# Attention phase: separate PSUM banks for the Q, K and V projections, each shared with one group of probability transposes, with reordered engine slots

A Trainium2 kernel in raw Bass, reviewed for correctness before it was run.

## The reference

~~~python
import numpy as np
import jax
import jax.numpy as jnp
def _softmax(x, axis=-1):
    return jax.nn.softmax(x, axis=axis)
def _gelu(x):
    return jax.nn.gelu(x, approximate=True)
def _silu(x):
    return jax.nn.silu(x)
def _sigmoid(x):
    return jax.nn.sigmoid(x)
def _layernorm(x, axis=-1, eps=1e-05):
    m = jnp.mean(x, axis=axis, keepdims=True)
    v = jnp.var(x, axis=axis, keepdims=True)
    return (x - m) / jnp.sqrt(v + eps)
def _scatter_add(tgt, idx, src, axis=0):
    return tgt.at[idx].add(src)
def _segment_sum(src, seg, n):
    return jax.ops.segment_sum(src, seg, n)
kernel_name = 'mk_macaron_d1_jaxref_r8_cac156'
def setup_inputs(seed: int=0):
    np.random.seed(seed)
    _w = jnp.asarray
    def _L0_attn_setup():
        import jax, jax.numpy as jnp
        import numpy as np
        B, M, D, H, K, V = (4, 256, 128, 16, 64, 64)
        key = jax.random.key(seed)
        ks = jax.random.split(key, 5)
        return {'x': jax.random.normal(ks[0], (B, M, D), dtype=jnp.float32), 'P_q': jax.random.normal(ks[1], (H, D, K), dtype=jnp.float32) * 0.02, 'P_k': jax.random.normal(ks[2], (H, D, K), dtype=jnp.float32) * 0.02, 'P_v': jax.random.normal(ks[3], (H, D, V), dtype=jnp.float32) * 0.02, 'P_o': jax.random.normal(ks[4], (H, D, V), dtype=jnp.float32) * 0.02}
    _L0_attn_in = _L0_attn_setup()
    def _L0_ffn_setup():
        import jax, jax.numpy as jnp
        import numpy as np
        B, S, H = (2, 256, 128)
        E, F, K = (64, 64, 8)
        G, TG = (8, 4)
        SCALE = 2.5
        F_SH = 64
        def _gate(x, gate_w, gate_bias):
            scores = jax.nn.sigmoid(x @ gate_w.T)
            sc = scores + gate_bias[None, :]
            T = x.shape[0]
            group_scores = jax.lax.top_k(sc.reshape(T, G, E // G), 2)[0].sum(-1)
            _, gidx = jax.lax.top_k(group_scores, TG)
            gmask = jnp.zeros((T, G), sc.dtype).at[jnp.arange(T)[:, None], gidx].set(1.0)
            smask = jnp.repeat(gmask, E // G, axis=1)
            masked = jnp.where(smask > 0, sc, -jnp.inf)
            _, tidx = jax.lax.top_k(masked, K)
            tw = jnp.take_along_axis(scores, tidx, axis=1)
            tw = tw / (tw.sum(-1, keepdims=True) + 1e-20)
            return (tidx, tw * SCALE)
        key = jax.random.key(seed)
        ks = jax.random.split(key, 9)
        def w(k, shape, fan_in):
            return jax.random.normal(k, shape, jnp.float32) / np.float32(np.sqrt(fan_in))
        return {'hidden_states': jax.random.normal(ks[0], (B, S, H), jnp.float32), 'gate_w': w(ks[1], (E, H), H), 'gate_bias': jax.random.normal(ks[2], (E,), jnp.float32) * 0.01, 'We_gate': w(ks[3], (E, H, F), H), 'We_up': w(ks[4], (E, H, F), H), 'We_down': w(ks[5], (E, F, H), F), 'Ws_gate': w(ks[6], (H, F_SH), H), 'Ws_up': w(ks[7], (H, F_SH), H), 'Ws_down': w(ks[8], (F_SH, H), F_SH)}
    _L0_ffn_in = _L0_ffn_setup()
    _d = {'L0_attn_x': _L0_attn_in['x'], 'L0_attn_P_q': _L0_attn_in['P_q'], 'L0_attn_P_k': _L0_attn_in['P_k'], 'L0_attn_P_v': _L0_attn_in['P_v'], 'L0_attn_P_o': _L0_attn_in['P_o'], 'L0_ffn_gate_w': _L0_ffn_in['gate_w'], 'L0_ffn_gate_bias': _L0_ffn_in['gate_bias'], 'L0_ffn_We_gate': _L0_ffn_in['We_gate'], 'L0_ffn_We_up': _L0_ffn_in['We_up'], 'L0_ffn_We_down': _L0_ffn_in['We_down'], 'L0_ffn_Ws_gate': _L0_ffn_in['Ws_gate'], 'L0_ffn_Ws_up': _L0_ffn_in['Ws_up'], 'L0_ffn_Ws_down': _L0_ffn_in['Ws_down']}
    _x0 = _d['L0_attn_x']
    _d['L0_attn_x'] = jax.random.normal(jax.random.fold_in(jax.random.key(seed), 1), (16, 256, 128), dtype=_x0.dtype)
    del _x0
    return _d
def reference(L0_attn_x, L0_attn_P_q, L0_attn_P_k, L0_attn_P_v, L0_attn_P_o, L0_ffn_gate_w, L0_ffn_gate_bias, L0_ffn_We_gate, L0_ffn_We_up, L0_ffn_We_down, L0_ffn_Ws_gate, L0_ffn_Ws_up, L0_ffn_Ws_down):
    def _L0_attn_ref(x, P_q, P_k, P_v, P_o):
        import jax, jax.numpy as jnp
        import numpy as np
        B, M, D, H, K, V = (4, 256, 128, 16, 64, 64)
        Q = jnp.einsum('bmd,hdk->bhmk', x, P_q)
        Kt = jnp.einsum('bmd,hdk->bhmk', x, P_k)
        Vt = jnp.einsum('bmd,hdv->bhmv', x, P_v)
        scale = 1.0 / jnp.sqrt(jnp.asarray(K, dtype=x.dtype))
        logits = jnp.einsum('bhmk,bhnk->bhmn', Q, Kt) * scale
        m = logits.shape[-1]
        causal = jnp.tril(jnp.ones((m, m), dtype=bool))
        logits = jnp.where(causal[None, None], logits, jnp.asarray(-jnp.inf, dtype=logits.dtype))
        weights = jax.nn.softmax(logits, axis=-1)
        o = jnp.einsum('bhmn,bhnv->bhmv', weights, Vt)
        y = jnp.einsum('bhmv,hdv->bmd', o, P_o)
        return y
    def _L0_ffn_ref(hidden_states, gate_w, gate_bias, We_gate, We_up, We_down, Ws_gate, Ws_up, Ws_down):
        import jax, jax.numpy as jnp
        import numpy as np
        B, S, H = (2, 256, 128)
        E, F, K = (64, 64, 8)
        G, TG = (8, 4)
        SCALE = 2.5
        F_SH = 64
        def _gate(x, gate_w, gate_bias):
            scores = jax.nn.sigmoid(x @ gate_w.T)
            sc = scores + gate_bias[None, :]
            T = x.shape[0]
            group_scores = jax.lax.top_k(sc.reshape(T, G, E // G), 2)[0].sum(-1)
            _, gidx = jax.lax.top_k(group_scores, TG)
            gmask = jnp.zeros((T, G), sc.dtype).at[jnp.arange(T)[:, None], gidx].set(1.0)
            smask = jnp.repeat(gmask, E // G, axis=1)
            masked = jnp.where(smask > 0, sc, -jnp.inf)
            _, tidx = jax.lax.top_k(masked, K)
            tw = jnp.take_along_axis(scores, tidx, axis=1)
            tw = tw / (tw.sum(-1, keepdims=True) + 1e-20)
            return (tidx, tw * SCALE)
        b, s, h = hidden_states.shape
        x = hidden_states.reshape(-1, h).astype(jnp.float32)
        tidx, tw = _gate(x, gate_w, gate_bias)
        T = x.shape[0]
        w_dense = jnp.zeros((T, E), tw.dtype).at[jnp.arange(T)[:, None], tidx].add(tw)
        def body(acc, ws):
            wg, wu, wdn, cw = ws
            hmid = jax.nn.silu(x @ wg) * (x @ wu)
            return (acc + cw[:, None] * (hmid @ wdn), None)
        y, _ = jax.lax.scan(body, jnp.zeros_like(x), (We_gate, We_up, We_down, w_dense.T))
        y = y.reshape(b, s, h)
        shared = jax.nn.silu(hidden_states @ Ws_gate) * (hidden_states @ Ws_up) @ Ws_down
        return y + shared
    x = L0_attn_x
    x = x + 0.5 * _L0_ffn_ref(_layernorm(x, axis=-1), L0_ffn_gate_w, L0_ffn_gate_bias, L0_ffn_We_gate, L0_ffn_We_up, L0_ffn_We_down, L0_ffn_Ws_gate, L0_ffn_Ws_up, L0_ffn_Ws_down)
    x = x + _L0_attn_ref(_layernorm(x, axis=-1), L0_attn_P_q, L0_attn_P_k, L0_attn_P_v, L0_attn_P_o)
    x = x + 0.5 * _L0_ffn_ref(_layernorm(x, axis=-1), L0_ffn_gate_w, L0_ffn_gate_bias, L0_ffn_We_gate, L0_ffn_We_up, L0_ffn_We_down, L0_ffn_Ws_gate, L0_ffn_Ws_up, L0_ffn_Ws_down)
    return x
_drawn_inputs = setup_inputs
def setup_inputs(seed=0):
    import zlib
    import numpy as np
    out = dict(_drawn_inputs(seed))
    spreads = {}
    factors = {'L0_attn_P_q': 6.67, 'L0_attn_P_k': 8.0}
    for name, (base, spread) in spreads.items():
        noise = np.random.default_rng([zlib.crc32(name.encode()), seed]).standard_normal(out[name].shape)
        drawn = base * np.exp(spread * noise) if base else spread * noise
        out[name] = jnp.asarray(drawn.astype(out[name].dtype))
    for name, factor in factors.items():
        out[name] = (out[name] * factor).astype(out[name].dtype)
    return out
~~~

## The kernel before

This version passed the check below.

Parts that the change does not touch are left out, as marked.

~~~python
from contextlib import ExitStack
import concourse.bass as bass
from concourse import mybir
F32 = mybir.dt.float32
F32R = mybir.dt.float32r
BF16 = mybir.dt.bfloat16
ALU = mybir.AluOpType
ACT = mybir.ActivationFunctionType
AX_X = mybir.AxisListType.X
P = 128
D = 128
E = 64
F = 64
NG = 8
TOPK_GROUPS = 4
PAIRS = E // 2
SLOTS = PAIRS + 1
H = 16
HD = 64
SEQ = 256
CT = 4
CHUNK = CT * P
SCALE = 2.5
LN_EPS = 1e-5
OFF = -3.0e38
TAKEN = -3.3e38
MASKED = -1.0e30
LEAD_F = 6
GROUP = 8
SPREAD = 4
PIECES_AFTER = {1: (9, 10, 11), 3: (12, 13, 14), 5: (15, 16, 17)}
LANDINGS = 6
SPLITS = {3: (3,), 4: (4,), 5: (5,), 8: (6,), 10: (7,), 11: (8,), 12: (9,), 13: (10,), 14: (11,),
          28: (12, 13, 14), 30: (15,), 31: (16,), 32: (17,)}
LEAD_A = 3
def weight_pieces(w, dr):
    pieces = []
    n = GROUP * P
    def add(hi, lo, src):
        rows, cols = hi.shape
        pieces.append((w["landing"][0:rows, len(pieces) % LANDINGS, 0:cols], hi, lo, src))
# ... lines 42 to 56 left out
def ffn(nc, tag, w, x_all, psum, mix_rows, load=None, out=None):
    NC = x_all.shape[1] // CT
    gate_bank, up_bank = psum[0:3], psum[3:6]
    acc, misc = psum[6], psum[7]
    with ExitStack() as ctx:
        def sb(name, shape, dt=F32):
            return ctx.enter_context(nc.sbuf_tensor(tag + name, shape, dt))
        def sem(name):
            return ctx.enter_context(nc.semaphore(tag + name))
# ... lines 66 to 113 left out
        GROUPS = PAIRS // SPREAD
        LN_STEPS = 3
        ROUTE_STEPS = 25
        MOMENTS, APPLY, TURN_XN, LOGITS, TURN_LOGITS, ROUTE_FROM, TURN_MIX = 6, 7, 9, 11, 13, 14, 27
        TURN_PO = (20, 22)
# ... lines 119 to 141 left out
        def _(pe):
            def turn_gw():
                pe.wait_ge(ident_ready, 1)
                pe.wait_ge(gw_landed, 16)
                nc.tensor.transpose(acc[:, 0:E], gw_raw[:, :], w["ident"][0:E, 0:E]).then_inc(gw_turned, 1)
            def turn_po(i):
                if i == 0:
# ... lines 149 to 152 left out
                for j in range(4):
                    mm = nc.tensor.transpose(misc[:, j * P:(j + 1) * P], po_raw[:, (4 * i + j) * P:(4 * i + j + 1) * P],
                                             w["ident"][:, :])
                mm.then_inc(po_turned, 1)
            def turn_xn(n):
                pe.wait_ge(ln_step, LN_STEPS * n + 3)
                for j in range(CT):
                    mm = nc.tensor.transpose(misc[:, j * P:(j + 1) * P], xn[:, j, :], w["ident"][:, :])
                mm.then_inc(xn_turned, 1)
            def logits(n):
                pe.wait_ge(xT_lo_done, n + 1)
# ... lines 164 to 166 left out
                for a, (wk, xt) in enumerate((("gw_hi", xT_hi), ("gw_lo", xT_hi), ("gw_hi", xT_lo))):
                    mm = nc.tensor.matmul(misc[:, :], w[wk][:, :], xt[:, half(n, CHUNK)],
                                          start=(a == 0), stop=(a == 2))
                mm.then_inc(logits_done, 1)
            def turn_logits(n):
                pe.wait_ge(score_done, 2 * n + 1)
                for j in range(CT):
                    mm = nc.tensor.transpose(misc[:, j * P:(j + 1) * P], yT[:, j * P:(j + 1) * P], w["ident"][:, :])
                mm.then_inc(logits_done, 1)
            def turn_mix(n):
                pe.wait_ge(route_step, ROUTE_STEPS * (n + 1))
# ... lines 178 to 180 left out
                for j in range(CT // 2):
                    mm = nc.tensor.transpose(misc[:, j * P:(j + 1) * P], mix[:, j * P:(j + 1) * P],
                                             w["ident"][:, :])
                mm.then_inc(mix_turned, 1)
            def three(bank, kind, p, rhs_hi, rhs_lo, start=True, stop=True):
                hi, lo = w[kind + "_hi"][:, p * P:(p + 1) * P], w[kind + "_lo"][:, p * P:(p + 1) * P]
# ... lines 187 to 217 left out
            def turn_y(c, last):
                pe.wait_ge(yT_done, c + 1)
                pe.wait_ge(mixT_done, c + 1 if last else c + 2)
                for j in range(CT):
                    mm = nc.tensor.transpose(misc[:, j * P:(j + 1) * P], yT[:, j * P:(j + 1) * P], w["ident"][:, :])
                mm.then_inc(y_turned, 1)
            def slot(c, q, last):
                if q < SLOTS or not last:
# ... lines 226 to 251 left out
        def _(act):
            def weight_high(n):
                act.wait_ge(landed[n], 16)
                raw, hi, _, _ = pieces[n]
                nc.scalar.copy(hi, raw).then_inc(hi_split, 1)
            def copy_po(i):
                act.wait_ge(po_turned, i + 1)
                nc.scalar.copy(w["po_hi"][:, 4 * i * P:4 * (i + 1) * P], misc[:, :]).then_inc(po_copied, 1)
            def xT_high(n):
                act.wait_ge(xn_turned, n + 1)
                nc.scalar.copy(xT_hi[:, half(n, CHUNK)], misc[:, :]).then_inc(xT_hi_done, 1)
            def sigmoid(n):
                act.wait_ge(logits_done, 2 * n + 1)
                nc.scalar.activation(yT[:, :], misc[:, :], ACT.Sigmoid).then_inc(score_done, 1)
            def copy_score(n):
                act.wait_ge(logits_done, 2 * n + 2)
# ... lines 268 to 271 left out
            def copy_mixT(n):
                act.wait_ge(mix_turned, n + 1)
                if not (isinstance(n, int) and n == 0):
                    act.wait_ge(mix_stored, 32 * n)
                nc.scalar.copy(mixT[:, :], misc[:, 0:CHUNK // 2]).then_inc(mixT_done, 1)
            def silu(c, p):
                act.wait_ge(gate_done, SLOTS * c + p + 1)
# ... lines 279 to 281 left out
            def high(c, p):
# ... lines 283 to 286 left out
                if p >= 3 or not (isinstance(c, int) and c == 0):
                    act.wait_ge(down_done, SLOTS * c + p - 2)
                nc.scalar.copy(hid_hi[:, p % 3, :], hid[:, p % 3, :]).then_inc(hid_hi_done, 1)
            def copy_y(c):
                act.wait_ge(down_done, SLOTS * (c + 1))
                nc.scalar.mul(yT[:, :], acc[:, :], 0.5).then_inc(yT_done, 1)
            def slot(c, q, last):
                if q == SLOTS + 3:
# ... lines 295 to 312 left out
            if load:
                act.wait_ge(gw_turned, 1)
                nc.scalar.copy(w["gw_hi"][:, 0:E], acc[:, 0:E]).then_inc(gw_split, 1)
            xT_high(0)
            if load:
# ... lines 318 to 330 left out
        def _(dve):
# ... lines 332 to 337 left out
            def weight_low(n):
                dve.wait_ge(hi_split, n + 1)
                raw, hi, lo, _ = pieces[n]
                nc.vector.tensor_tensor(lo, raw, hi.bitcast(F32), ALU.subtract).then_inc(lo_split, 1)
            def po_low(i):
                dve.wait_ge(po_copied, i + 1)
# ... lines 344 to 366 left out
            def xT_low(n):
                dve.wait_ge(xT_hi_done, n + 1)
                nc.vector.tensor_tensor(xT_lo[:, half(n, CHUNK)], misc[:, :],
                                        xT_hi[:, half(n, CHUNK)].bitcast(F32), ALU.subtract).then_inc(xT_lo_done, 1)
            def route(n, i):
                tt, V = nc.vector.tensor_tensor, nc.vector
# ... lines 373 to 455 left out
            def gated_product(c, p):
                dve.wait_ge(silu_done, SLOTS * c + p + 1)
                dve.wait_ge(up_done, SLOTS * c + p + 1)
                nc.vector.tensor_tensor(hid[:, p % 3, :], up_bank[p % 3][:, :], hid[:, p % 3, :], ALU.mult).then_inc(gated, 1)
            def weighted_product(c, p):
                dve.wait_ge(gated, SLOTS * c + p + 1)
# ... lines 462 to 466 left out
            def update_x(c):
                dve.wait_ge(y_turned, c + 1)
                t = x_all[:, tiles(c), :].rearrange("p t d -> p (t d)")
                nc.vector.tensor_tensor(t, misc[:, :], t, ALU.add).then_inc(x_updated, 1)
            def slot(c, q, last):
                routing = not last and ROUTE_FROM <= q <= ROUTE_FROM + ROUTE_STEPS // 2
# ... lines 473 to 494 left out
            if load:
                for kind in ("wd_hi", "wd_lo"):
                    nc.vector.memset(w[kind][F:P, PAIRS * P:SLOTS * P].bitcast(F32), 0.0).then_inc(wd_padded, 1)
            ln_moments(0)
            ln_apply(0)
# ... lines 500 to 517 left out
        def _(pool):
            def first_constants():
                nc.gpsimd.memset(w["ident"][:, :], 0.0).then_inc(const_step, 1)
                pool.wait_ge(const_step, 1)
                nc.gpsimd.affine_select(out=w["ident"][:, :], in_=w["ident"][:, :], compare_op=ALU.not_equal,
# ... lines 523 to 546 left out
            def rstd_of(n):
                pool.wait_ge(ln_step, LN_STEPS * n + 2)
                nc.gpsimd.tensor_tensor(veps[:, :], moments[:, :, 1], w["eps"][:, 0:veps.shape[1]], ALU.add).then_inc(rstd_step, 1)
                pool.wait_ge(rstd_step, 2 * n + 1)
                if not (isinstance(n, int) and n == 0):
# ... lines 552 to 557 left out
            def slot(c, q, last):
                if q < SLOTS or not last:
                    low(*place(c, q))
                if not last and q == MOMENTS:
# ... lines 562 to 571 left out
        def _(sp):
# ... lines 573 to 579 left out
            def spread(n, g):
                if g == 0:
                    sp.wait_ge(mix_stored, 32 * (n + 1))
                if g >= 2 or not (isinstance(n, int) and n == 0):
                    sp.wait_ge(weighted, PAIRS * n + SPREAD * (g - 1))
                rows = mix_rows[n] if isinstance(n, int) else mix_rows[bass.ds(n, 1)].rearrange("a e t -> (a e) t")
# ... lines 586 to 589 left out
            def store_x(c):
                sp.wait_ge(x_updated, c + 1)
                sp.dma_start(out[:, tiles(c), :], x_all[:, tiles(c), :]).then_inc(stored, 16)
            def piece(n):
                raw, _, _, src = pieces[n]
                if n >= attn_piece:
                    sp.wait_ge(lo_split, shared_piece)
                elif n >= shared_piece:
                    sp.wait_ge(lo_split, LANDINGS + 1)
                elif n >= LANDINGS:
                    sp.wait_ge(lo_split, n - LANDINGS + 1)
                if len(src.shape) == 3:
# ... lines 602 to 621 left out
                    piece(n)
                sp.dma_start(x_all[:, CT:, :], x[:, CT:, :]).then_inc(x_rest, 16)
                for n in range(LANDINGS, LANDINGS + 3):
                    piece(n)
            chunk(0)
            with sp.Fori(1, NC) as n:
                chunk(n)
            if out is not None:
                store_x(NC - 1)
                sp.wait_ge(stored, 16 * NC)
            sp.wait_ge(mix_stored, 32 * NC)
def attention(nc, w, x_all, psum):
    TB = SEQ // P
    NB = x_all.shape[1] // TB
    QUADS = H // 4
    STEPS = 2 * QUADS
    NPB = P + SEQ
    scores_late, scores_early = psum[0:2], psum[2]
    ring = psum[3:6]
    q_bank = v_bank = ring[0]
    k_bank = ring[1]
    turn_bank = (ring[2], ring[1], ring[2])
    o_bank, acc = psum[6], psum[7]
    with ExitStack() as ctx:
        def sb(name, shape, dt=F32):
            return ctx.enter_context(nc.sbuf_tensor("a_" + name, shape, dt))
        def sem(name):
            return ctx.enter_context(nc.semaphore("a_" + name))
        xn = sb("xn", [P, TB, D])
        stats, moments = sb("stats", [P, TB, 6]), sb("moments", [P, TB, 2])
        veps, rstd = sb("veps", [P, TB]), sb("rstd", [P, TB])
        hold = sb("hold", [P, 1])
        xT_hi = sb("xT_hi", [P, 2, SEQ], F32R)
        xT_lo = sb("xT_lo", [P, 2, SEQ], F32R)
        qT = sb("qT", [P, 2, 2, SEQ])
        kZ = sb("kZ", [P, 2, 2, 2, SEQ])
        v = sb("v", [P, 2, TB, 4 * HD])
        prob = sb("prob", [P, 2, 4 * NPB])
        probT = sb("probT", [P, 4 * NPB])
        oT_hi = sb("oT_hi", [P, 2, 2, SEQ], F32R)
        oT_lo = sb("oT_lo", [P, 2, 2, SEQ], F32R)
        yT = sb("yT", [P, SEQ])
        top, bias = sb("top", [P, 2, 2, 2, 2]), sb("bias", [P, 2, 2, 2, 2])
        mass, inv = sb("mass", [P, 2, 2, 2, 2]), sb("inv", [P, 2, 2, 2, 2])
        zeroed = sem("zeroed")
        ln_step, rstd_step, xn_turned = sem("ln_step"), sem("rstd_step"), sem("xn_turned")
        xT_hi_done, xT_lo_done = sem("xT_hi_done"), sem("xT_lo_done")
        proj_done, q_read, k_read, v_read = sem("proj_done"), sem("q_read"), sem("k_read"), sem("v_read")
        scores_done, top_step, bias_done = sem("scores_done"), sem("top_step"), sem("bias_done")
        exp_done, inv_done, normed = sem("exp_done"), sem("inv_done"), sem("normed")
        prob_turned, probT_done = sem("prob_turned"), sem("probT_done")
        o_done, oT_hi_done, oT_done, out_done = sem("o_done"), sem("oT_hi_done"), sem("oT_done"), sem("out_done")
        yT_done, y_turned, x_updated = sem("yT_done"), sem("y_turned"), sem("x_updated")
        LN_STEPS = 3
        def at(c, k):
            return STEPS * c + k, 2 * c + k // QUADS
        def tiles(b):
            return slice(b * TB, (b + 1) * TB) if isinstance(b, int) else bass.ds(b * TB, TB)
        def run(engine, engine_slot):
            for k in range(LEAD_A):
                engine_slot(0, k, False)
            with engine.Fori(0, NB // 2 - 1) as c:
                for k in range(LEAD_A, STEPS + LEAD_A):
                    engine_slot(c, k, False)
            for k in range(LEAD_A, STEPS + LEAD_A):
                engine_slot(NB // 2 - 1, k, True)
        block = ctx.enter_context(nc.Block())
        @block.tensor
        def _(pe):
            def turn_xn(c, k):
                s, b = at(c, k)
                pe.wait_ge(ln_step, LN_STEPS * (b + 1) + 3)
                pe.wait_ge(v_read, s + 1)
                turn_xn_tiles()
            def turn_xn_tiles():
                for j in range(TB):
                    mm = nc.tensor.transpose(v_bank[:, j * P:(j + 1) * P], xn[:, j, :], w["ident"][:, :])
                mm.then_inc(xn_turned, 1)
            def project_qk(c, k, a, last):
                s, b = at(c, k)
                side, quad = k // QUADS % 2, k % QUADS
                xh, xl = xT_hi[:, side, :], xT_lo[:, side, :]
                if a == 0 and quad == 0:
                    pe.wait_ge(xT_lo_done, b + 1)
                if a == 0 and quad == 2 and k >= LEAD_A:
                    pe.wait_ge(x_updated, b)
                if a == 0 and quad == 3 and not (last and k == STEPS - 1):
                    pe.wait_ge(xT_lo_done, b + 2)
                if a == 0:
                    pe.wait_ge(v_read, s)
                elif not (isinstance(c, int) and c == 0 and k < 2):
                    pe.wait_ge(probT_done, 3 * s - 4)
                kind = ("pq", "pk")[a]
                for pair in range(2):
                    cols = slice((2 * quad + pair) * P, (2 * quad + pair + 1) * P)
                    o = (q_bank, k_bank)[a][:, pair * SEQ:(pair + 1) * SEQ]
                    hi, lo = w[kind + "_hi"][:, cols], w[kind + "_lo"][:, cols]
                    nc.tensor.matmul(o, hi, xh, start=True, stop=False)
                    nc.tensor.matmul(o, lo, xh, start=False, stop=False)
                    mm = nc.tensor.matmul(o, hi, xl, start=False, stop=True)
                mm.then_inc(proj_done, 1)
            def project_v(c, k):
                s, _ = at(c, k)
                side, quad = k // QUADS % 2, k % QUADS
                xh, xl = xT_hi[:, side, :], xT_lo[:, side, :]
                pe.wait_ge(q_read, s + 1)
                cols = slice(quad * 4 * HD, (quad + 1) * 4 * HD)
                hi, lo = w["pv_hi"][:, cols], w["pv_lo"][:, cols]
                for j in range(TB):
                    o = v_bank[:, j * SEQ:(j + 1) * SEQ]
                    t = slice(j * P, (j + 1) * P)
                    nc.tensor.matmul(o, xh[:, t], hi, start=True, stop=False)
                    nc.tensor.matmul(o, xh[:, t], lo, start=False, stop=False)
                    mm = nc.tensor.matmul(o, xl[:, t], hi, start=False, stop=True)
                mm.then_inc(proj_done, 1)
            def score_early(c, k):
                s, _ = at(c, k)
                i = k % 2
                pe.wait_ge(q_read, s + 1)
                pe.wait_ge(k_read, s + 1)
                pe.wait_ge(exp_done, 2 * s)
                for pair in range(2):
                    early = scores_early[:, pair * SEQ:(pair + 1) * SEQ]
                    nc.tensor.matmul(early, qT[:, i, pair, 0:P], kZ[:, i, pair, :, 0:P], start=True, stop=False)
                    mm = nc.tensor.matmul(early, w["ident_b"][:, :], w["mask"][:, :], start=False, stop=True)
                mm.then_inc(scores_done, 1)
            def score_late(c, k):
                i = k % 2
                for pair in range(2):
                    late = scores_late[pair]
                    nc.tensor.matmul(late[:, :], qT[:, i, pair, P:SEQ], kZ[:, i, pair, :, :], start=True, stop=False)
                    nc.tensor.matmul(late[:, :].rearrange("p (h n) -> p h n", h=2)[:, :, P:SEQ], w["ident_b"][:, :],
                                     w["mask"][:, :], start=False, stop=True).then_inc(scores_done, 1)
            def turn_prob(c, k, g, live):
                s, _ = at(c, k)
                pe.wait_ge(normed, 2 * s + (1 if g == 0 else 2))
                if g == 1 and live:
                    pe.wait_ge(k_read, s + 2)
                elif g == 2:
                    pe.wait_ge(probT_done, 3 * s + 1)
                elif not (isinstance(c, int) and c == 0 and k == 0):
                    pe.wait_ge(probT_done, 3 * s - g)
                bank = turn_bank[g]
                for j in range(4):
                    n = 4 * g + j
                    mm = nc.tensor.transpose(bank[:, j * P:(j + 1) * P], prob[:, k % 2, n * P:(n + 1) * P],
                                             w["ident"][:, :])
                mm.then_inc(prob_turned, 1)
            def weigh_values(c, k):
                s, _ = at(c, k)
                i = k % 2
                pe.wait_ge(v_read, s + 1)
                pe.wait_ge(oT_done, s)
                for pair in range(2):
                    pe.wait_ge(probT_done, 3 * s + 2 + pair)
                    for kb in range(2):
                        for h in range(2):
                            hh = 2 * pair + h
                            cols = slice(hh * NPB + kb * SEQ, hh * NPB + (SEQ if kb == 0 else NPB))
                            mm = nc.tensor.matmul(o_bank[h * HD:(h + 1) * HD, pair * SEQ + kb * P:(pair + 1) * SEQ],
                                                  v[:, i, kb, hh * HD:(hh + 1) * HD], probT[:, cols],
                                                  start=(kb == 0), stop=(kb == 1))
                mm.then_inc(o_done, 1)
            def output(c, k):
                s, b = at(c, k)
                quad = k % QUADS
                pe.wait_ge(oT_done, s + 1)
                if quad == 0:
                    pe.wait_ge(yT_done, b)
                for pair in range(2):
                    n = 2 * quad + pair
                    hi, lo = w["po_hi"][:, n * P:(n + 1) * P], w["po_lo"][:, n * P:(n + 1) * P]
                    oh, ol = oT_hi[:, k % 2, pair, :], oT_lo[:, k % 2, pair, :]
                    nc.tensor.matmul(acc[:, 0:SEQ], hi, oh, start=(n == 0), stop=False)
                    nc.tensor.matmul(acc[:, 0:SEQ], lo, oh, start=False, stop=False)
                    mm = nc.tensor.matmul(acc[:, 0:SEQ], hi, ol, start=False, stop=(n == 2 * QUADS - 1))
                mm.then_inc(out_done, 1)
            def turn_y(c, k, live):
                s, b = at(c, k)
                pe.wait_ge(yT_done, b)
                if live:
                    pe.wait_ge(v_read, s + 1)
                for j in range(TB):
                    mm = nc.tensor.transpose(v_bank[:, j * P:(j + 1) * P], yT[:, j * P:(j + 1) * P],
                                             w["ident"][:, :])
                mm.then_inc(y_turned, 1)
            def slot(c, k, last):
                live = k < STEPS or not last
                soft = k >= 1 and (k - 1 < STEPS or not last)
                if live:
                    project_qk(c, k, 0, last)
                    project_qk(c, k, 1, last)
                if live:
                    project_v(c, k)
                if k >= 2 and (k - 2 < STEPS or not last):
                    output(c, k - 2)
                if soft:
                    turn_prob(c, k - 1, 0, live)
                if live:
                    score_early(c, k)
                if soft:
                    turn_prob(c, k - 1, 1, live)
                    turn_prob(c, k - 1, 2, live)
                if k % QUADS == 1 and k >= LEAD_A:
                    turn_y(c, k, live)
                if k % QUADS == 2 and not last:
                    turn_xn(c, k)
                if live:
                    score_late(c, k)
                if soft:
                    weigh_values(c, k - 1)
            pe.wait_ge(ln_step, LN_STEPS)
            turn_xn_tiles()
            run(pe, slot)
        @block.scalar
        def _(act):
            def xT_high(n, side):
                act.wait_ge(xn_turned, n + 1)
                nc.scalar.copy(xT_hi[:, side, :], v_bank[:, 0:SEQ]).then_inc(xT_hi_done, 1)
            def exps(c, k, pair):
                s, _ = at(c, k)
                i = k % 2
                if pair == 0 and not (isinstance(c, int) and c == 0 and k < 2):
                    act.wait_ge(prob_turned, 3 * s - 3)
                act.wait_ge(bias_done, 2 * s + pair + 1)
                early = scores_early[:, pair * SEQ:(pair + 1) * SEQ]
                for h in range(2):
                    o = (2 * pair + h) * NPB
                    nc.scalar.activation(prob[:, i, o:o + P], early[:, h * P:(h + 1) * P], ACT.Exp,
                                         bias=bias[:, i, pair, 0, h:h + 1], scale=HD ** -0.5,
                                         accum_out=mass[:, i, pair, 0, h:h + 1])
                    e = nc.scalar.activation(prob[:, i, o + P:o + NPB],
                                             scores_late[pair][:, h * SEQ:(h + 1) * SEQ], ACT.Exp,
                                             bias=bias[:, i, pair, 1, h:h + 1], scale=HD ** -0.5,
                                             accum_out=mass[:, i, pair, 1, h:h + 1])
                e.then_inc(exp_done, 1)
            def oT_high(c, k):
# ... lines 859 to 861 left out
                act.wait_ge(o_done, s + 1)
                nc.scalar.copy(oT_hi[:, k % 2, :, :], o_bank[:, :].rearrange("p (a n) -> p a n", a=2))\
                    .then_inc(oT_hi_done, 1)
            def copy_k(c, k):
# ... lines 866 to 869 left out
                for h in range(2):
                    rows = slice(h * HD, (h + 1) * HD)
                    cp = nc.scalar.copy(kZ[rows, k % 2, :, h, :], k_bank[rows, :].rearrange("p (a n) -> p a n", a=2))
                cp.then_inc(k_read, 1)
            def copy_probT(c, k):
                s, _ = at(c, k)
                for g in range(3):
                    act.wait_ge(prob_turned, 3 * s + g + 1)
                    if g == 0:
                        act.wait_ge(o_done, s)
                    nc.scalar.copy(probT[:, g * 4 * P:(g + 1) * 4 * P],
                                   turn_bank[g][:, :]).then_inc(probT_done, 1)
            def copy_y(c, k):
                _, b = at(c, k)
                act.wait_ge(out_done, QUADS * b)
                nc.scalar.copy(yT[:, :], acc[:, 0:SEQ]).then_inc(yT_done, 1)
            def slot(c, k, last):
                soft = k >= 1 and (k - 1 < STEPS or not last)
                if soft:
                    exps(c, k - 1, 0)
                if k >= 2 and (k - 2 < STEPS or not last):
                    oT_high(c, k - 2)
                if soft:
                    exps(c, k - 1, 1)
                if k < STEPS or not last:
                    copy_k(c, k)
                if k % QUADS == 1 and k >= LEAD_A:
                    copy_y(c, k)
                if soft:
                    copy_probT(c, k - 1)
                if k % QUADS == 2 and not last:
                    xT_high(at(c, k)[1] + 1, (k // QUADS + 1) % 2)
            xT_high(0, 0)
            run(act, slot)
        @block.vector
        def _(dve):
            def ln_moments(n):
                if not (isinstance(n, int) and n == 0):
                    dve.wait_ge(rstd_step, 2 * n)
                for j in range(TB):
                    i = nc.vector.bn_stats(stats[:, j, :], x_all[:, tiles(n), :][:, j, :])
                i.then_inc(ln_step, 1)
                dve.wait_ge(ln_step, LN_STEPS * n + 1)
                nc.vector.memset(hold[:, :], 0.0)
                for j in range(TB):
                    i = nc.vector.bn_aggr(moments[:, j, :], stats[:, j, :])
                i.then_inc(ln_step, 1)
            def ln_apply(n):
                dve.wait_ge(rstd_step, 2 * n + 2)
                dve.wait_ge(xn_turned, n)
                for j in range(TB):
                    i = nc.vector.tensor_scalar(xn[:, j, :], x_all[:, tiles(n), :][:, j, :], moments[:, j, 0:1],
                                                rstd[:, j:j + 1], ALU.subtract, ALU.mult)
                i.then_inc(ln_step, 1)
            def xT_low(n, side):
                dve.wait_ge(xT_hi_done, n + 1)
                nc.vector.tensor_tensor(xT_lo[:, side, :], v_bank[:, 0:SEQ], xT_hi[:, side, :].bitcast(F32),
                                        ALU.subtract).then_inc(xT_lo_done, 1)
            def copy_q(c, k):
                s, _ = at(c, k)
                if not (isinstance(c, int) and c == 0 and k < 2):
                    dve.wait_ge(scores_done, 3 * s - 3)
                dve.wait_ge(proj_done, 3 * s + 1)
                nc.vector.tensor_copy(qT[:, k % 2, :, :], q_bank[:, :].rearrange("p (a n) -> p a n", a=2))\
                    .then_inc(q_read, 1)
            def copy_v(c, k):
                s, _ = at(c, k)
                if not (isinstance(c, int) and c == 0 and k < 2):
                    dve.wait_ge(o_done, s - 1)
                dve.wait_ge(proj_done, 3 * s + 3)
                nc.vector.tensor_copy(v[:, k % 2, :, :], v_bank[:, :].rearrange("p (a n) -> p a n", a=TB))\
                    .then_inc(v_read, 1)
            def normalise(c, k, pair):
                s, _ = at(c, k)
                i = k % 2
                dve.wait_ge(exp_done, 2 * s + pair + 1)
                nc.vector.reciprocal(inv[:, i, pair, :, :], mass[:, i, pair, :, :]).then_inc(inv_done, 1)
                dve.wait_ge(inv_done, 2 * s + pair + 1)
                for h in range(2):
                    o = (2 * pair + h) * NPB
                    for late, (a, b) in enumerate(((o, o + P), (o + P, o + NPB))):
                        m = nc.vector.tensor_scalar(prob[:, i, a:b], prob[:, i, a:b],
                                                    inv[:, i, pair, late, h:h + 1], None, ALU.mult)
                m.then_inc(normed, 1)
            def oT_low(c, k):
                s, _ = at(c, k)
                dve.wait_ge(oT_hi_done, s + 1)
                nc.vector.tensor_tensor(oT_lo[:, k % 2, :, :], o_bank[:, :].rearrange("p (a n) -> p a n", a=2),
                                        oT_hi[:, k % 2, :, :].bitcast(F32), ALU.subtract).then_inc(oT_done, 1)
            def maxima(c, k):
                s, _ = at(c, k)
                i = k % 2
                dve.wait_ge(scores_done, 3 * s + 1)
                early = scores_early[:, :].rearrange("p (a h n) -> p a h n", a=2, h=2)
                nc.vector.tensor_reduce(top[:, i, :, 0, :], early, AX_X, ALU.max)
                for pair in range(2):
                    dve.wait_ge(scores_done, 3 * s + pair + 2)
                    late = scores_late[pair][:, :].rearrange("p (h n) -> p h n", h=2)
                    nc.vector.tensor_reduce(top[:, i, pair, 1, :], late, AX_X, ALU.max).then_inc(top_step, 1)
                    dve.wait_ge(top_step, 2 * s + pair + 1)
                    nc.vector.tensor_scalar(bias[:, i, pair, :, :], top[:, i, pair, :, :], -HD ** -0.5, None,
                                            ALU.mult).then_inc(bias_done, 1)
            def update_x(c, k):
                _, b = at(c, k)
                dve.wait_ge(y_turned, b)
                t = x_all[:, tiles(b - 1), :].rearrange("p t d -> p (t d)")
                nc.vector.tensor_tensor(t, v_bank[:, 0:SEQ], t, ALU.add).then_inc(x_updated, 1)
            def slot(c, k, last):
                live = k < STEPS or not last
                soft = k >= 1 and (k - 1 < STEPS or not last)
                b = at(c, k)[1]
                if live:
                    copy_q(c, k)
                if k >= 2 and (k - 2 < STEPS or not last):
                    oT_low(c, k - 2)
                if soft:
                    normalise(c, k - 1, 0)
                    normalise(c, k - 1, 1)
                if k % QUADS == 1 and not last:
                    ln_moments(b + 1)
                if k % QUADS == 2 and not last:
                    ln_apply(b + 1)
                if live:
                    copy_v(c, k)
                if k % QUADS == 1 and k >= LEAD_A:
                    update_x(c, k)
                if k % QUADS == 2 and not last:
                    xT_low(b + 1, (k // QUADS + 1) % 2)
                if live:
                    maxima(c, k)
            for i in range(2):
                for h in range(2):
                    rows = slice((1 - h) * HD, (2 - h) * HD)
                    nc.vector.memset(kZ[rows, i, :, h, :], 0.0)
            ln_moments(0)
            ln_apply(0)
# ... lines 1006 to 1008 left out
        def _(pool):
            def rstd_of(n):
                pool.wait_ge(ln_step, LN_STEPS * n + 2)
                nc.gpsimd.tensor_tensor(veps[:, :], moments[:, :, 1], w["eps"][:, 0:veps.shape[1]], ALU.add).then_inc(rstd_step, 1)
                pool.wait_ge(rstd_step, 2 * n + 1)
                nc.gpsimd.tensor_tensor(rstd[:, :], veps[:, :], w["minus_half"][:, 0:TB], ALU.pow)\
# ... lines 1015 to 1018 left out
def macaron(nc, x, P_q, P_k, P_v, P_o, gate_w, gate_bias, We_gate, We_up, We_down, Ws_gate, Ws_up, Ws_down, out):
    B, M, _ = x.shape
# ... lines 1021 to 1026 left out
    mix_rows = nc.dram_tensor("mix_rows", (tiles // CT, E, CHUNK), F32, kind="Internal").ap()
    with ExitStack() as ctx:
        def sb(name, shape, dt=F32):
            return ctx.enter_context(nc.sbuf_tensor(name, shape, dt))
# ... lines 1031 to 1035 left out
        with nc.sbuf_tensor("landing", [P, LANDINGS, H * HD], F32) as landing:
# ... lines 1037 to 1042 left out
        w["bias"] = sb("gate_bias", [P, E])
        w["ident"] = sb("ident", [P, P])
        w["ident_b"] = sb("ident_b", [P, P], BF16)
        w["mask"] = sb("mask", [P, 2 * P], BF16)
# ... lines 1047 to 1049 left out
        psum = [ctx.enter_context(nc.psum_tensor(f"bank{i}", [P, 512], F32)) for i in range(8)]
        ffn(nc, "f1_", w, x_all, psum, mix_rows, load=(x_v, dr))
        attention(nc, w, x_all, psum)
        ffn(nc, "f2_", w, x_all, psum, mix_rows, out=out_v)
_INS = ["L0_attn_x", "L0_attn_P_q", "L0_attn_P_k", "L0_attn_P_v", "L0_attn_P_o", "L0_ffn_gate_w", "L0_ffn_gate_bias",
        "L0_ffn_We_gate", "L0_ffn_We_up", "L0_ffn_We_down", "L0_ffn_Ws_gate", "L0_ffn_Ws_up", "L0_ffn_Ws_down"]
def kernel(**inputs):
# ... lines 1057 to 1062 left out
    for name in _INS:
        a = _np.ascontiguousarray(inputs[name])
        arrays[f"in_{name}"] = a
        args.append(nc.dram_tensor(f"in_{name}", a.shape, _mybir.dt.from_np(a.dtype), kind="ExternalInput").ap())
    x = arrays["in_L0_attn_x"]
    out = nc.dram_tensor("out_0", x.shape, _mybir.dt.from_np(x.dtype), kind="ExternalOutput").ap()
# ... lines 1069 to 1072 left out
~~~

## The change

The change gives the Q, K and V projections of a step a PSUM bank each and lets each group of probability transposes use the bank of one projection. The projections of a step then no longer queue behind each other's copies. The y and xn transposes borrow the Q bank as `spare_bank`. TensorE turns the first probability group before the output projection, and VectorE normalises the first pair before it copies Q, so that the softmax chain starts earlier.

~~~diff
--- before.py
+++ after.py
@@ -636,12 +636,10 @@
     QUADS = H // 4
     STEPS = 2 * QUADS
     NPB = P + SEQ
     scores_late, scores_early = psum[0:2], psum[2]
-    ring = psum[3:6]
-    q_bank = v_bank = ring[0]
-    k_bank = ring[1]
-    turn_bank = (ring[2], ring[1], ring[2])
+    q_bank, k_bank, v_bank = turn_bank = psum[3:6]
+    spare_bank = q_bank
     o_bank, acc = psum[6], psum[7]
     with ExitStack() as ctx:
         def sb(name, shape, dt=F32):
             return ctx.enter_context(nc.sbuf_tensor("a_" + name, shape, dt))
@@ -690,13 +688,13 @@
         def _(pe):
             def turn_xn(c, k):
                 s, b = at(c, k)
                 pe.wait_ge(ln_step, LN_STEPS * (b + 1) + 3)
-                pe.wait_ge(v_read, s + 1)
+                pe.wait_ge(probT_done, 3 * s - 2)
                 turn_xn_tiles()
             def turn_xn_tiles():
                 for j in range(TB):
-                    mm = nc.tensor.transpose(v_bank[:, j * P:(j + 1) * P], xn[:, j, :], w["ident"][:, :])
+                    mm = nc.tensor.transpose(spare_bank[:, j * P:(j + 1) * P], xn[:, j, :], w["ident"][:, :])
                 mm.then_inc(xn_turned, 1)
             def project_qk(c, k, a, last):
                 s, b = at(c, k)
                 side, quad = k // QUADS % 2, k % QUADS
@@ -706,12 +704,10 @@
                 if a == 0 and quad == 2 and k >= LEAD_A:
                     pe.wait_ge(x_updated, b)
                 if a == 0 and quad == 3 and not (last and k == STEPS - 1):
                     pe.wait_ge(xT_lo_done, b + 2)
-                if a == 0:
-                    pe.wait_ge(v_read, s)
-                elif not (isinstance(c, int) and c == 0 and k < 2):
-                    pe.wait_ge(probT_done, 3 * s - 4)
+                if not (isinstance(c, int) and c == 0 and k < 2):
+                    pe.wait_ge(probT_done, 3 * s - 5 + a)
                 kind = ("pq", "pk")[a]
                 for pair in range(2):
                     cols = slice((2 * quad + pair) * P, (2 * quad + pair + 1) * P)
                     o = (q_bank, k_bank)[a][:, pair * SEQ:(pair + 1) * SEQ]
@@ -723,9 +719,10 @@
             def project_v(c, k):
                 s, _ = at(c, k)
                 side, quad = k // QUADS % 2, k % QUADS
                 xh, xl = xT_hi[:, side, :], xT_lo[:, side, :]
-                pe.wait_ge(q_read, s + 1)
+                if not (isinstance(c, int) and c == 0 and k < 2):
+                    pe.wait_ge(probT_done, 3 * s - 3)
                 cols = slice(quad * 4 * HD, (quad + 1) * 4 * HD)
                 hi, lo = w["pv_hi"][:, cols], w["pv_lo"][:, cols]
                 for j in range(TB):
                     o = v_bank[:, j * SEQ:(j + 1) * SEQ]
@@ -754,14 +751,12 @@
                                      w["mask"][:, :], start=False, stop=True).then_inc(scores_done, 1)
             def turn_prob(c, k, g, live):
                 s, _ = at(c, k)
                 pe.wait_ge(normed, 2 * s + (1 if g == 0 else 2))
-                if g == 1 and live:
-                    pe.wait_ge(k_read, s + 2)
-                elif g == 2:
-                    pe.wait_ge(probT_done, 3 * s + 1)
-                elif not (isinstance(c, int) and c == 0 and k == 0):
-                    pe.wait_ge(probT_done, 3 * s - g)
+                if live:
+                    pe.wait_ge((q_read, k_read, v_read)[g], s + 2)
+                elif g == 2 or not (isinstance(c, int) and c == 0 and k == 0):
+                    pe.wait_ge(probT_done, 3 * s - 2 + g)
                 bank = turn_bank[g]
                 for j in range(4):
                     n = 4 * g + j
                     mm = nc.tensor.transpose(bank[:, j * P:(j + 1) * P], prob[:, k % 2, n * P:(n + 1) * P],
@@ -799,11 +794,11 @@
             def turn_y(c, k, live):
                 s, b = at(c, k)
                 pe.wait_ge(yT_done, b)
                 if live:
-                    pe.wait_ge(v_read, s + 1)
+                    pe.wait_ge(probT_done, 3 * s - 2)
                 for j in range(TB):
-                    mm = nc.tensor.transpose(v_bank[:, j * P:(j + 1) * P], yT[:, j * P:(j + 1) * P],
+                    mm = nc.tensor.transpose(spare_bank[:, j * P:(j + 1) * P], yT[:, j * P:(j + 1) * P],
                                              w["ident"][:, :])
                 mm.then_inc(y_turned, 1)
             def slot(c, k, last):
                 live = k < STEPS or not last
@@ -812,12 +807,12 @@
                     project_qk(c, k, 0, last)
                     project_qk(c, k, 1, last)
                 if live:
                     project_v(c, k)
+                if soft:
+                    turn_prob(c, k - 1, 0, live)
                 if k >= 2 and (k - 2 < STEPS or not last):
                     output(c, k - 2)
-                if soft:
-                    turn_prob(c, k - 1, 0, live)
                 if live:
                     score_early(c, k)
                 if soft:
                     turn_prob(c, k - 1, 1, live)
@@ -836,9 +831,9 @@
         @block.scalar
         def _(act):
             def xT_high(n, side):
                 act.wait_ge(xn_turned, n + 1)
-                nc.scalar.copy(xT_hi[:, side, :], v_bank[:, 0:SEQ]).then_inc(xT_hi_done, 1)
+                nc.scalar.copy(xT_hi[:, side, :], spare_bank[:, 0:SEQ]).then_inc(xT_hi_done, 1)
             def exps(c, k, pair):
                 s, _ = at(c, k)
                 i = k % 2
                 if pair == 0 and not (isinstance(c, int) and c == 0 and k < 2):
@@ -922,9 +917,9 @@
                                                 rstd[:, j:j + 1], ALU.subtract, ALU.mult)
                 i.then_inc(ln_step, 1)
             def xT_low(n, side):
                 dve.wait_ge(xT_hi_done, n + 1)
-                nc.vector.tensor_tensor(xT_lo[:, side, :], v_bank[:, 0:SEQ], xT_hi[:, side, :].bitcast(F32),
+                nc.vector.tensor_tensor(xT_lo[:, side, :], spare_bank[:, 0:SEQ], xT_hi[:, side, :].bitcast(F32),
                                         ALU.subtract).then_inc(xT_lo_done, 1)
             def copy_q(c, k):
                 s, _ = at(c, k)
                 if not (isinstance(c, int) and c == 0 and k < 2):
@@ -972,19 +967,20 @@
             def update_x(c, k):
                 _, b = at(c, k)
                 dve.wait_ge(y_turned, b)
                 t = x_all[:, tiles(b - 1), :].rearrange("p t d -> p (t d)")
-                nc.vector.tensor_tensor(t, v_bank[:, 0:SEQ], t, ALU.add).then_inc(x_updated, 1)
+                nc.vector.tensor_tensor(t, spare_bank[:, 0:SEQ], t, ALU.add).then_inc(x_updated, 1)
             def slot(c, k, last):
                 live = k < STEPS or not last
                 soft = k >= 1 and (k - 1 < STEPS or not last)
                 b = at(c, k)[1]
+                if soft:
+                    normalise(c, k - 1, 0)
                 if live:
                     copy_q(c, k)
                 if k >= 2 and (k - 2 < STEPS or not last):
                     oT_low(c, k - 2)
                 if soft:
-                    normalise(c, k - 1, 0)
                     normalise(c, k - 1, 1)
                 if k % QUADS == 1 and not last:
                     ln_moments(b + 1)
                 if k % QUADS == 2 and not last:
~~~

## The check

The check is the build for the chip, then a run in the instruction-level simulator with its race detector on. The run must end, and the outputs must be finite and agree with the reference within bounds. The ways it can end:

A. it passes
B. a data race: two accesses to the same memory (SBUF, PSUM or DRAM) that nothing orders, a PSUM bank conflict among them
C. a semaphore race: a wait that different increments can meet, or an increment or clear that is not ordered with a wait and can change what the wait sees
D. deadlock or hang: instructions wait on each other for ever, whether the build finds the cycle, the simulator stops, or the run times out
E. NaN or inf turns up in an output or on the way
F. wrong values: finite, but they differ from the reference by more than the check allows
G. a read of memory that was never written or still holds another tile's data, or an access out of bounds
H. the build refuses the kernel: no space, an operand or instruction that the hardware rules do not allow, or a check of the builder such as low-precision accumulation
I. the chip stops the program with an error

## The review, before the run

Notation: s is the global step, 8c+k. Slot s projects step s and turns the probabilities of step s-1. `probT_done`, `prob_turned` and `proj_done` rise by 3 per step, `q_read`, `k_read` and `v_read` by 1.

**Steady state, s >= 2**
- Bank 3 (Q, group 0, spare): `project_qk` with a=0 waits for `probT_done >= 3s-5`, which is group 0 of step s-2. Safe.
- Bank 4 (K, group 1): the wait is 3s-4, group 1 of step s-2. Safe.
- Bank 5 (V, group 2): the wait is 3s-3, group 2 of step s-2. Safe.
- In live slots `turn_prob` waits for `(q_read, k_read, v_read)[g] >= s+2` in its own numbering, so the current slot's projection has been copied out. In the dead slot k=8, `3*s - 2 + g` is the previous step's copy of the same bank.

**Spare bank**
- `turn_y` and `turn_xn` wait for `probT_done >= 3s-2`, the copy of group 0 turned in the same slot.
- The next Q projection waits for `x_updated >= b` at quad 2 and for `xT_lo_done >= b+2` at quad 3, which cover the readers.
- The dead `turn_y` at k=9 follows `weigh_values`, which waited for all three copies.
- The first `turn_xn_tiles` is covered by `xT_lo_done >= 1`.

**Deadlock**
- `normalise(k-1, 0)` needs only `exps(k-1, 0)`, first in the ACT slot. `copy_q` needs the projection TensorE has already issued.
- `output(k-2)` needs `oT_low`, which needs `oT_high`. ACT issues that before `copy_k`.
- `copy_v` needs `proj_done >= 3s+3`, issued before any `turn_prob`. `copy_probT` follows `copy_k` and `copy_y`, and neither depends on it. No cycle found.

**Edges lost through reordering**
- `output` still waits on `oT_done`, `weigh_values` on `oT_done` and `v_read`, and `copy_y` on `out_done`. These are explicit and do not rely on the old order.
- The reuse of `prob`, `mass`, `bias` and the three score banks is ordered as before.

**First two steps: the least trusted place**
All three projections skip their wait when `c == 0 and k < 2`. For s=1 the formulas give at most 0, so they would order nothing anyway. Each bank then needs another edge between the copy of step 0 and the projection of step 1.
- Q: `score_early(0)` made TensorE wait for `q_read >= 1`. Safe.
- K: the same function waited for `k_read >= 1`. Safe.
- V: no such edge exists. Before `project_v(0, 1)`, TensorE has waited only on `ln_step >= 3`, `xT_lo_done >= 1`, `q_read >= 1`, `k_read >= 1` and `exp_done >= 0`.

VectorE increments `q_read` in `copy_q(0)`, before it issues `copy_v(0)`, so that count says nothing about the V copy. `k_read` comes from ACT. The first TensorE waits on `v_read` are in `turn_prob(0, 0, 2)` and `weigh_values(0, 0)`, both later in slot 1 than `project_v(0, 1)`.

So the step-1 matmuls overwrite all 512 columns of bank 5 with nothing ordering them after VectorE's `copy_v(0)` read of that bank. The old code closed this with `pe.wait_ge(v_read, s)` before the Q projection, which the diff removes. The guard needs `v_read >= 1` at s=1.

By likely timing, `copy_v(0)` finishes during the fp32 score matmuls of slot 0, so the values would probably be right. A detector that follows ordering should still report the pair. The Trainium skill's PSUM page says a TensorE write and a VectorE access on one bank and quadrant must be guarded by a semaphore.

**Numerics, shapes, space**
Arithmetic and tile shapes are unchanged. The chained assignment unpacks three banks and also keeps the list as `turn_bank`. No allocation was added.

Chances: A 9%, B 84%, C 1%, D 3%, E 0.5%, F 1.5%, G 0.5%, H 0.3%, I 0.2%.
Forecast: B

## The result

The version failed with a data race.

~~~text
PsumBankConflict: PSUM bank conflict (core 0): PE WRITE(bank5) and the earlier DVE READ(bank5) both use PSUM bank 5, partitions 0-31, and nothing orders them: the earlier instruction is DVE instruction #981 and engine PE is only synchronized with DVE instructions through #980. Two engines may not access one 2048-byte PSUM bank within the same 32-partition quadrant at the same time, reads included and whether or not their bytes overlap (here partitions 0-127 on DVE and 0-127 on PE): the bank is one single-ported RAM per partition and the hardware does not arbitrate. On trn2 the NEFF runs to completion and NRT reports TRAINIUM_NC_ERROR_TYPE_PSUM_COLLISION (NRT_EXEC_COMPLETED_WITH_ERR, code 1004), a colliding read can return corrupted data and a colliding Activation or DVE write is mostly dropped; measured for every pairing of a PE write, an Activation read or write and a DVE read or write in one block, clean across quadrants and across banks. Order the two with a semaphore wait, or put them on different banks. (neuron-cc's scheduler fences such pairs, in a pass concourse does not run; Tile serializes the accesses to each PSUM bank.)
Prior Instruction I-5813 : DVE TensorCopy wait:S[a_proj_done]>=3 out=[dt.float32@a_v_set:[[1024, 128], [1, 512]]] in=[dt.float32@bank5_set:[[512, 128], [1, 512]]]  update:S[a_v_read]++1
Current Instruction I-3904 :  PE Matmult out=[dt.float32@bank5_set:[[512, 128], [1, 256]]] in=[dt.float32r@pv_hi_set+256:[[1024, 128], [1, 256]], dt.float32r@a_xT_hi_set:[[512, 128], [1, 128]]] start_tensor_calc=True stop_tensor_calc=False tile_size=(128, 128) tile_position=(0, 0) 
~~~

## The repair

A later version passed the same check. Against the failing version:

~~~diff
--- before.py
+++ after.py
@@ -701,33 +701,37 @@
                 xh, xl = xT_hi[:, side, :], xT_lo[:, side, :]
                 if a == 0 and quad == 0:
                     pe.wait_ge(xT_lo_done, b + 1)
                 if a == 0 and quad == 2 and k >= LEAD_A:
                     pe.wait_ge(x_updated, b)
                 if a == 0 and quad == 3 and not (last and k == STEPS - 1):
                     pe.wait_ge(xT_lo_done, b + 2)
                 if not (isinstance(c, int) and c == 0 and k < 2):
                     pe.wait_ge(probT_done, 3 * s - 5 + a)
+                elif k == 1:
+                    pe.wait_ge((q_read, k_read)[a], 1)
                 kind = ("pq", "pk")[a]
                 for pair in range(2):
                     cols = slice((2 * quad + pair) * P, (2 * quad + pair + 1) * P)
                     o = (q_bank, k_bank)[a][:, pair * SEQ:(pair + 1) * SEQ]
                     hi, lo = w[kind + "_hi"][:, cols], w[kind + "_lo"][:, cols]
                     nc.tensor.matmul(o, hi, xh, start=True, stop=False)
                     nc.tensor.matmul(o, lo, xh, start=False, stop=False)
                     mm = nc.tensor.matmul(o, hi, xl, start=False, stop=True)
                 mm.then_inc(proj_done, 1)
             def project_v(c, k):
                 s, _ = at(c, k)
                 side, quad = k // QUADS % 2, k % QUADS
                 xh, xl = xT_hi[:, side, :], xT_lo[:, side, :]
                 if not (isinstance(c, int) and c == 0 and k < 2):
                     pe.wait_ge(probT_done, 3 * s - 3)
+                elif k == 1:
+                    pe.wait_ge(v_read, 1)
                 cols = slice(quad * 4 * HD, (quad + 1) * 4 * HD)
                 hi, lo = w["pv_hi"][:, cols], w["pv_lo"][:, cols]
                 for j in range(TB):
                     o = v_bank[:, j * SEQ:(j + 1) * SEQ]
                     t = slice(j * P, (j + 1) * P)
                     nc.tensor.matmul(o, xh[:, t], hi, start=True, stop=False)
                     nc.tensor.matmul(o, xh[:, t], lo, start=False, stop=False)
                     mm = nc.tensor.matmul(o, xl[:, t], hi, start=False, stop=True)
                 mm.then_inc(proj_done, 1)
~~~

## Which parts matter

Each of these was run through the same check:

- only the part of the repair at lines 710 to 710 (from `kind = ("pq", "pk")[a]`) of the failing version: failed with a data race, as before
- only the part of the repair at lines 725 to 725 (from `cols = slice(quad * 4 * HD, (quad + 1) * 4 * HD)`) of the failing version: passed the check

## Why

**The fault.** The guard on the V projection leaves out the second trip of the unrolled head:

`if not (isinstance(c, int) and c == 0 and k < 2):`
`    pe.wait_ge(probT_done, 3 * s - 3)`

At s=0 nothing in the attention phase has used bank 5, so this phase has no earlier access to wait for. At s=1 bank 5 still holds the V projection of step 0, which VectorE reads in `copy_v(0, 0)`. Removing the exemption would not help: `3 * s - 3` is 0 at s=1, and a wait for 0 orders nothing.

**Identifying the pair.**
- The VectorE instruction waits for `a_proj_done` >= 3 and writes `a_v_set`. In `copy_v` the wait is `3 * s + 3`, so s=0.
- The TensorE instruction reads `pv_hi_set+256`. Columns start at `quad * 4 * HD`, so quad is 1. With that reader it is the first matmul of `project_v(0, 1)`, which writes columns 0 to 255 of bank 5. The copy reads all 512.

**What TensorE had waited for.** Before that matmul, in the attention phase:
- `ln_step` >= 3, before the first xn transposes;
- `xT_lo_done` >= 1, at quad 0;
- `q_read` >= 1 and `k_read` >= 1, in `score_early(0, 0)`;
- `exp_done` >= 0, which is empty.

The latest VectorE event among these is the `q_read` increment in `copy_q(0, 0)`. In VectorE's slot 0 no other instruction stands between `copy_q` and `copy_v`, since `normalise`, `oT_low`, `ln_moments` and `ln_apply` are all off at k=0. This fits the message: PE is synchronized through #980 and the read is #981. The first TensorE wait on `v_read` is in `turn_prob(0, 0, 2)`, later in slot 1.

**What the change removed.** Earlier `q_bank` and `v_bank` were one bank, and `if a == 0: pe.wait_ge(v_read, s)` stood before the Q projection. At s=1 that asked for `v_read` >= 1 and covered `project_v` by program order. With three banks the wait became a `probT_done` count, which says nothing until the first probability group has been copied.

From s=2 on the count is enough. `probT_done` >= 3 at s=2 means that group 2 of step 0 has been turned and copied, and `turn_prob` wrote that group only after `v_read` >= 2.

**The repair.** The lines in `project_v`,
`elif k == 1:`
`    pe.wait_ge(v_read, 1)`,
are the cure. The run with only that part passed. It orders the matmul after the read itself, so it removes the hazard rather than hiding it. It cannot block for ever: `copy_v(0, 0)` needs `proj_done` >= 3, and TensorE reaches that in slot 0.

The other part, `pe.wait_ge((q_read, k_read)[a], 1)`, is not needed. Alone it failed with a data race, as before. It repeats what `score_early(0, 0)` already waits for, though it would matter if that order changed (not run).

**Not settled.** No run shows whether the copy and the matmul overlap in time. The score matmuls of slot 0 stand between the two V projections on TensorE, and nothing shown times them against the copy.

## On a chip

Possibly: nothing orders the two, and if they overlap, the Trainium skill's PSUM page says the chip does not arbitrate, the run ends with status 1004, and the colliding read mostly gets wrong data, which here would be the V values of step 0. Whether they overlap on a chip is not shown, since the score matmuls stand between the two V projections.

## The review in hindsight

The review was right in letter and cause. The deciding step was to take the exempted trips apart from the steady state, list every TensorE wait before `project_v(0, 1)`, and ask for each bank which of them covers the copy of step 0. That gave `q_read` for Q, `k_read` for K and nothing for V.

It also closed the tempting way out by noting that `q_read` is raised "before it issues `copy_v(0)`, so that count says nothing about the V copy". The tool's #980 and #981 fit exactly that.

The guard it named, `v_read >= 1` at s=1, is the part of the repair that passed alone. Its finding that Q and K were already safe fits the same run, which passed without the other part.

## What to carry to other kernels

When a change swaps a wait on a bank's own reader for a wait on a later user of that bank, recount the first trips: the later user may not have run yet, and then the wait asks for 0 or less or is skipped. For each bank, find the wait that orders its first reuse after its first read. A count raised by an earlier instruction of the reading engine, as `q_read` was here, does not cover a read issued after it.
